# A change to a kernel

A Trainium2 kernel in Tile for eight cores. Each change is traced through the code before it is run; then its result is given, and at the end why.

## The inputs

From the reference program:

~~~python
kernel_name = 'mk_adaln_d1_jaxref_r8_dfd153'
~~~

The reference program's inputs, by name, type and shape, before any split over the cores:

~~~text
L0_attn_hidden_states: bfloat16 [2, 2048, 128]
L0_attn_Wq: bfloat16 [128, 128]
L0_attn_bq: bfloat16 [128]
L0_attn_Wk: bfloat16 [128, 128]
L0_attn_bk: bfloat16 [128]
L0_attn_Wv: bfloat16 [128, 128]
L0_attn_bv: bfloat16 [128]
L0_attn_Wo: bfloat16 [128, 128]
L0_attn_bo: bfloat16 [128]
L0_attn_Wtq: bfloat16 [2, 128]
L0_attn_btq: bfloat16 [2]
L0_attn_Wfq: bfloat16 [128, 2]
L0_attn_bfq: bfloat16 [128]
L0_ffn_router_w: bfloat16 [16, 128]
L0_ffn_bias: bfloat16 [16]
L0_ffn_gate_w: bfloat16 [16, 128, 128]
L0_ffn_up_w: bfloat16 [16, 128, 128]
L0_ffn_down_w: bfloat16 [16, 128, 128]
L0_ffn_sh_gate_w: bfloat16 [128, 256]
L0_ffn_sh_up_w: bfloat16 [128, 256]
L0_ffn_sh_down_w: bfloat16 [256, 128]
L0_c: bfloat16 [2, 128]
L0_wmod: bfloat16 [128, 768]
~~~

## The kernel

This version passes the check below. Parts that the changes do not touch are left out, as marked.

~~~python
import numpy as np
import ml_dtypes
import concourse.bass as bass
import concourse.tile as tile
from concourse import mybir
F32 = mybir.dt.float32
BF = mybir.dt.bfloat16
FH = mybir.dt.float16
I32 = mybir.dt.int32
ALU = mybir.AluOpType
ACT = mybir.ActivationFunctionType
AX = mybir.AxisListType
P = 128
NTOK = 2048
CAUSAL = 2.0 ** 40
STEEP = 2.0 ** 60
WEDGE = 2.0 ** -12
L_MIN = 1.0e-28
L_MAX = 1.0e28
def input_shard_spec():
    return {
        "L0_attn_hidden_states": ("core_a", None, None),
        "L0_c": ("core_a", None),
    }
# ... lines 25 to 37 stand in the diff
    return np.repeat(tri * 1e-30, P, axis=0).astype(np.float32)
def kernel(tc, ins, outs):
    nc = tc.nc
    V, S, G, T, SY = nc.vector, nc.scalar, nc.gpsimd, nc.tensor, nc.sync
    out = outs[0]
    mk_dram = nc.inline_tensor(_const_masks(), name="cst_mk")
    sel_dram = nc.inline_tensor(_const_sel(), name="cst_sel")
    tri_dram = nc.inline_tensor(_const_tri(), name="cst_tri")
    with (
        tc.tile_pool(name="sb", bufs=1) as sb,
        tc.tile_pool(name="wk", bufs=2) as wk,
        tc.tile_pool(name="ps", bufs=1, space=bass.MemoryType.PSUM) as ps,
    ):
        def st(name, shape, dt=F32):
            return sb.tile(shape, dt, name=name)
        NB = {"S": 3, "D": 2, "c": 2, "m": 1}
        def pt(tag, shape=(P, 512), dt=F32):
            return ps.tile(list(shape), dt, tag=tag, name="ps_" + tag, bufs=NB[tag])
        x_sb = st("x_sb", [P, 4, 4, P], BF)
# ... lines 57 to 90 stand in the diff
        SY.dma_start(out=bofq[:, 0, :], in_=ins["L0_attn_bo"][:].partition_broadcast(P))
        SY.dma_start(out=bofq[:, 1, :], in_=ins["L0_attn_bfq"][:].partition_broadcast(P))
        rw = st("rw", [16, P], BF)
        SY.dma_start(out=rw[:], in_=ins["L0_ffn_router_w"][:, :])
        ebias = st("ebias", [P, 16], BF)
        SY.dma_start(out=ebias[:], in_=ins["L0_ffn_bias"][:].partition_broadcast(P))
        tri = st("tri", [P, 16])
        SY.dma_start(out=tri[:], in_=tri_dram[:])
        gw = st("gw", [P, 18, P], BF)
        uw = st("uw", [P, 18, P], BF)
        dw = st("dw", [P, 18, P], BF)
        SY.dma_start(out=gw[:, 16:18, :], in_=ins["L0_ffn_sh_gate_w"][:].rearrange("d (e f) -> d e f", e=2))
        SY.dma_start(out=uw[:, 16:18, :], in_=ins["L0_ffn_sh_up_w"][:].rearrange("d (e f) -> d e f", e=2))
        SY.dma_start(out=dw[:, 16:18, :], in_=ins["L0_ffn_sh_down_w"][:].rearrange("(e f) d -> f e d", e=2))
# ... lines 105 to 156 stand in the diff
            for r in range(4):
                T.transpose(tp[:, r], x_sb[:, s, r], ident)
# ... lines 159 to 185 stand in the diff
        mw = pt("m")
        T.matmul(mw[:, 0:2], lhsT=onesN[:], rhs=w32[:], start=True, stop=True)
        modA = pt("c")
        for i in range(2):
            T.matmul(modA[:, 0:384], lhsT=cs2[:, i:i + 1].broadcast_to([P, P]), rhs=wmod[:, 0:384], start=i == 0,
# ... lines 191 to 213 stand in the diff
        sm = st("sm", [P, 16])
# ... lines 215 to 363 stand in the diff
        BT = st("BT", [P, P + 1])
# ... lines 365 to 370 stand in the diff
            mod_g = modA[:, 2 * P:4 * P].rearrange("p (k d) -> p k d", k=2)
            S.activation(out=gab[:], in_=mod_g, func=ACT.Abs, scale=2.0)
# ... lines 373 to 453 stand in the diff
                if s <= 2 * h:
                    g += [(s, (0, 1), 0, 256), (s, (2, 3), 0, 256)]
                else:
                    g += [(s, (0, 1, 2, 3), P, P)]
            return g
        def scores(h, grp):
            s, rr, q0, w = grp
            n = len(rr)
            qs_ = slice(256 * h + q0, 256 * h + q0 + w)
            diag = s >= 2 * h
            dp = pt("D", (P, n, w))
            for k, r in enumerate(rr):
                T.matmul(dp[:, k], lhsT=fkT[:, s], rhs=fqz[:, r, qs_], start=k == 0,
                         stop=(k == n - 1 and not diag), skip_group_check=True)
            if diag:
                T.matmul(dp[:, :, 0:P], lhsT=ident, rhs=cmask[:, rr[0]:rr[-1] + 1], start=False, stop=True,
                         skip_group_check=True)
            sp = pt("S", (P, n, w))
            for k, r in enumerate(rr):
                T.matmul(sp[:, k], lhsT=xT[:, s, r], rhs=GT[:, qs_], start=k == 0, stop=False, skip_group_check=True)
            return dp, sp
        def wedge(h, grp):
            s, rr, q0, w = grp
            n = len(rr)
            qs_ = slice(256 * h + q0, 256 * h + q0 + w)
            m1 = wk.tile([P, n, w], BF, tag="m1", name="m1", bufs=3)
            m2 = wk.tile([P, n, w], BF, tag="m2", name="m2", bufs=3)
            for k, r in enumerate(rr):
                t = 4 * s + r
                E = G if k % 2 == 1 else V
                E.tensor_scalar(out=m1[:, k], in0=ab[:, 0, qs_], scalar1=F[:, t, 3:4], scalar2=STEEP,
                                op0=ALU.is_gt, op1=ALU.mult)
            for k, r in enumerate(rr):
                t = 4 * s + r
                V.scalar_tensor_tensor(out=m2[:, k], in0=ab[:, 1, qs_], scalar=F[:, t, 4:5], in1=m1[:, k],
                                       op0=ALU.is_lt, op1=ALU.mult)
            return m2
# ... lines 491 to 497 stand in the diff
            T.matmul(sp[:], lhsT=negI[:], rhs=rl_[:], start=False, stop=True, skip_group_check=True)
        def weights(grp, sp):
            s, rr, q0, w = grp
            ex = wk.tile([P, len(rr), w], BF, tag="ex", name="ex", bufs=3)
            for k, r in enumerate(rr):
                S.activation(out=ex[:, k], in_=sp[:, k], func=ACT.Exp, scale=ms[:, 4 * s + r, 1:2])
            return ex
        def values(grp, ex, ctx, first, last):
            s, rr, q0, w = grp
            for k, r in enumerate(rr):
# ... lines 508 to 510 left out
        def advance(gen, n=1):
            for _ in range(n):
                if gen is not None:
                    next(gen, None)
        x1 = st("x1", [P, 4, P])
        lsum = st("lsum", [P, 4])
        h2T = st("h2T", [P, 512], FH)
# ... lines 518 to 520 left out
        def post(h):
            sl = slice(2 * h, 2 * h + 2)
            cols = slice(256 * h, 256 * h + 256)
            def tt(name, shape, dt=F32):
                return wk.tile(shape, dt, name=name, tag=name, bufs=2)
            ap = pt("m", (P, 2, P + 1))
# ... lines 527 to 529 left out
            yield
            rl = tt("rl2", [P, 2])
            V.reciprocal(out=rl[:], in_=ap[:, :, P])
            for i in range(2):
                V.scalar_tensor_tensor(out=x1[:, 2 * h + i], in0=ap[:, i, 0:P], scalar=rl[:, i:i + 1],
                                       in1=xc[:, 2 * h + i], op0=ALU.mult, op1=ALU.add)
            G.tensor_copy(out=lsum[:, sl], in_=rl[:])
# ... lines 537 to 544 left out
            G.tensor_tensor(out=rs2[:], in0=rs2[:], in1=half4[:, 0:2], op=ALU.pow)
            xh2 = tt("xh2", [P, 2, P], FH)
            for i in range(2):
                V.tensor_scalar(out=xh2[:, i], in0=x1[:, 2 * h + i], scalar1=mv2[:, i, 0:1], scalar2=rs2[:, i:i + 1],
                                op0=ALU.subtract, op1=ALU.mult)
            yield
            yield
            yield
            tp2 = pt("m", (P, 2, P), FH)
            for i in range(2):
                T.transpose(tp2[:, i], xh2[:, i], ident_h[:])
            V.tensor_scalar(out=h2T[:, cols], in0=tp2[:].rearrange("p s i -> p (s i)"), scalar1=cb1_c[:],
                            scalar2=sb_c, op0=ALU.mult, op1=ALU.add)
            yield
            mr = pt("m", (P, 2, 16))
            for i in range(2):
                c0 = 256 * h + P * i
                T.matmul(mr[:, i], lhsT=h2T[:, c0:c0 + P], rhs=rwT[:], start=True, stop=True)
            sc = tt("sc", [P, 2, 16])
            S.activation(out=sc[:], in_=mr[:], func=ACT.Tanh, scale=0.5)
            yield
            V.tensor_scalar(out=sc[:], in0=sc[:], scalar1=0.5, scalar2=0.5, op0=ALU.mult, op1=ALU.add)
            ss = tt("ss", [P, 2, 16])
            V.tensor_tensor(out=ss[:], in0=sc[:], in1=ebias[:].unsqueeze(1).broadcast_to([P, 2, 16]), op=ALU.add)
# ... lines 569 to 581 left out
            yield
# ... lines 583 to 585 left out
            V.tensor_tensor(out=g4, in0=gv.unsqueeze(2).broadcast_to([P, 2, 4, 4]),
                            in1=gv.unsqueeze(3).broadcast_to([P, 2, 4, 4]), op=ALU.subtract)
            V.tensor_tensor(out=gt[:], in0=gt[:], in1=tri[:].unsqueeze(1).broadcast_to([P, 2, 16]), op=ALU.add)
            V.tensor_scalar(out=gt[:], in0=gt[:], scalar1=0.0, scalar2=None, op0=ALU.is_gt)
            rk = tt("rk", [P, 8])
            V.tensor_reduce(out=rk[:], in_=gt[:].rearrange("p s (a b) -> p (s a) b", a=4), axis=AX.X, op=ALU.add)
            gm = tt("gm", [P, 8])
            V.tensor_scalar(out=gm[:], in0=rk[:], scalar1=1.5, scalar2=None, op0=ALU.is_lt)
            yield
            mk = tt("mk", [P, 2, 16])
            V.scalar_tensor_tensor(out=mk[:].rearrange("p s (g k) -> p (s g) k", k=4),
                                   in0=ss[:].rearrange("p s (g k) -> p (s g) k", k=4), scalar=1.0,
                                   in1=gm[:].unsqueeze(2).broadcast_to([P, 8, 4]), op0=ALU.add, op1=ALU.mult)
# ... lines 599 to 607 left out
            yield
            tw = tt("tw", [P, 2])
            V.tensor_reduce(out=tw[:], in_=gsel[:], axis=AX.X, op=ALU.add)
            V.tensor_scalar(out=tw[:], in0=tw[:], scalar1=1e-20, scalar2=None, op0=ALU.add)
            V.reciprocal(out=tw[:], in_=tw[:])
            cmb = tt("cmb", [P, 2, 16], BF)
            V.scalar_tensor_tensor(out=cmb[:], in0=gsel[:], scalar=2.5, in1=tw[:].unsqueeze(2).broadcast_to([P, 2, 16]),
                                   op0=ALU.mult, op1=ALU.mult)
            yield
            tpc = pt("m", (16, 2, P), BF)
            for i in range(2):
                T.transpose(tpc[:, i], cmb[:, i], ident)
            V.tensor_copy(out=cmT[:, cols], in_=tpc[:].rearrange("e s i -> e (s i)"))
            SY.dma_start(out=scr[h], in_=cmT[:, cols])
            for q in range(2):
                SY.dma_start(out=cbc[:, h, 8 * q:8 * q + 8, :].rearrange("p e t -> p (e t)"),
# ... lines 624 to 628 left out
        def up_half(n):
            h, k = units[n]
            tsl = slice(256 * h, 256 * h + 256)
            hp = pt("S", (P, 2, 256))
            up = pt("D", (P, 2, 256))
            for j in range(2):
                T.matmul(hp[:, j], lhsT=gw[:, 2 * k + j], rhs=h2T[:, tsl], start=True, stop=True)
            for j in range(2):
                T.matmul(up[:, j], lhsT=uw[:, 2 * k + j], rhs=h2T[:, tsl], start=True, stop=True)
            sl_ = wk.tile([P, 2, 256], BF, tag="sl", name="sl", bufs=3)
            S.activation(out=sl_[:], in_=hp[:], func=ACT.Silu)
# ... lines 640 to 651 stand in the diff
            h, k = units[n]
            if k == 8:
                yps[h] = pt("c", (P, 2, P))
            yp = yps[h]
            g = hid.pop(n)
            for j in range(2):
                for i in range(2):
                    T.matmul(yp[:, i], lhsT=g[:, j, P * i:P * i + P], rhs=dw[:, 2 * k + j],
                             start=(k == 8 and j == 0 and i == 0), stop=(k == 7 and j == 1),
                             skip_group_check=True)
            if k == 7:
                yg = wk.tile([P, 2, P], F32, tag="yg", name="yg", bufs=2)
                V.tensor_tensor(out=yg[:], in0=yp[:], in1=gb_r.unsqueeze(1).broadcast_to([P, 2, P]), op=ALU.mult)
                V.tensor_tensor(out=mine[:, 2 * h:2 * h + 2], in0=yg[:], in1=x1[:, 2 * h:2 * h + 2], op=ALU.add)
        every = [st("every%d" % q, [P, 8, P], BF) for q in range(4)]
        ov = out.rearrange("a (s p c) d -> p a s c d", s=4, p=P)
        def exchange(h):
            ev = [every[2 * h], every[2 * h + 1]]
            with tc.collective(replica_groups=[list(range(8))], shared_outs=[e[:] for e in ev], sems=1) as col:
                (recv,) = col.sems
                inc = 0
                for i in range(2):
                    inc += col.remote_dma_broadcast_einops(ev[i][:], mine[:, 2 * h + i], remote_sem=recv,
                                                           repeat="R p d -> S p R d")
# ... lines 676 to 683 stand in the diff
        ctx, dps, sps, m2s, exs = {}, {}, {}, {}, {}
        posts = None
        side = None
        def attention_step(i):
            nonlocal posts
            if 0 <= i - 3 < NG:
                h, g = seq[i - 3]
                first = i - 3 in (0, nA)
                last = i - 3 in (nA - 1, NG - 1)
                if first:
                    ctx[h] = pt("c", (P, 256))
                values(g, exs.pop(i - 3), ctx[h], first, last)
            if i < NG:
                h, g = seq[i]
                dps[i], sps[i] = scores(h, g)
                m2s[i] = wedge(h, g)
            if 0 <= i - 1 < NG:
                rl_ = distance(seq[i - 1][1], dps.pop(i - 1))
                penal(sps[i - 1], rl_, m2s.pop(i - 1))
            if 0 <= i - 2 < NG:
                exs[i - 2] = weights(seq[i - 2][1], sps.pop(i - 2))
# ... lines 705 to 736 stand in the diff
~~~

## The check

Each version is built for the chip and then run in the instruction-level simulator with its race detector on. The run must end, and the outputs must be finite and agree with the reference within bounds. A version can fail by a data race, a semaphore race, a deadlock, NaN or inf, wrong values, a read of memory that it has not written, or a refusal by the build. The simulator fills memory that was never written with NaN and refuses most reads of bytes that still belong to an earlier tile. Tile gives a tile its slot at its first write; tiles of one tag take their slots in the order in which the code first writes them, while other ready work may be reordered; a deadlock over slots is found when the kernel is built.

## Change 1, to the kernel above

~~~diff
--- before.py
+++ after.py
@@ -25,13 +25,13 @@
 def _const_masks():
     p = np.arange(P)
     diff = p[:, None] - p[None, :]
-    incl = np.where(diff > 0, CAUSAL, 0.0)
-    strict = np.where(diff >= 0, CAUSAL, 0.0)
+    incl = np.where(diff > 0, -0.5 * CAUSAL, 0.0)
+    strict = np.where(diff >= 0, -0.5 * CAUSAL, 0.0)
     return np.concatenate([incl] * 4 + [strict] * 3, axis=1).astype(ml_dtypes.bfloat16)
 def _const_sel():
     sel = np.zeros((P, 2, P), np.float32)
     for i in range(2):
-        sel[[10 + i, 12 + i, 14 + i], i, :] = 1.0
+        sel[[3 + i, 8 + i, 10 + i], i, :] = 1.0
     return sel.reshape(P, 2 * P).astype(ml_dtypes.bfloat16)
 def _const_tri():
     tri = (np.arange(4)[:, None] > np.arange(4)[None, :]).astype(np.float32).reshape(1, 16)
@@ -57,34 +57,30 @@
         xv = ins["L0_attn_hidden_states"][:].rearrange("b (s p r) d -> (b p) s r d", s=4, p=P)
         c_col = st("c_col", [P, 1], BF)
         wmod = st("wmod", [P, 6 * P], BF)
+        tq = st("tq", [P, 2], BF)
+        SY.dma_start(out=x_sb[:, 0], in_=xv[:, 0])
         SY.dma_start(out=c_col[:], in_=ins["L0_c"][:].rearrange("a d -> d a"))
-        SY.dma_start(out=x_sb[:, 0:2], in_=xv[:, 0:2])
+        SY.dma_start(out=x_sb[:, 1], in_=xv[:, 1])
         SY.dma_start(out=wmod[:], in_=ins["L0_wmod"][:, :])
         SY.dma_start(out=x_sb[:, 2:4], in_=xv[:, 2:4])
+        SY.dma_start(out=tq[:], in_=ins["L0_attn_Wtq"][:].rearrange("q d -> d q"))
         Wq = st("Wq", [P, P], BF)
         Wk = st("Wk", [P, P], BF)
         Wv = st("Wv", [P, P], BF)
         Wo = st("Wo", [P, P], BF)
-        tq = st("tq", [P, 2], BF)
         bcol = st("bcol", [P, 2], BF)
-        ident_t = st("ident_t", [P, P], BF)
-        ident = ident_t[:]
-        G.memset(ident_t[:], 0.0)
-        G.affine_select(out=ident_t[:], in_=ident_t[:], pattern=[[-1, P]], base=0, channel_multiplier=1,
-                        compare_op=ALU.not_equal, fill=1.0)
-        G.dma_start(out=tq[:], in_=ins["L0_attn_Wtq"][:].rearrange("q d -> d q"))
-        G.dma_start(out=Wk[:], in_=ins["L0_attn_Wk"][:, :])
-        G.dma_start(out=Wq[:], in_=ins["L0_attn_Wq"][:, :])
-        G.dma_start(out=bcol[:, 0:1], in_=ins["L0_attn_bq"][:].unsqueeze(1))
+        SY.dma_start(out=Wq[:], in_=ins["L0_attn_Wq"][:, :])
+        SY.dma_start(out=Wk[:], in_=ins["L0_attn_Wk"][:, :])
+        sel = st("sel", [P, 2, P], BF)
+        SY.dma_start(out=sel[:].rearrange("p k q -> p (k q)"), in_=sel_dram[:])
+        SY.dma_start(out=bcol[:, 0:1], in_=ins["L0_attn_bq"][:].unsqueeze(1))
         mtab = st("mtab", [P, 7, P], BF)
         SY.dma_start(out=mtab[:].rearrange("p k q -> p (k q)"), in_=mk_dram[:])
-        sel = st("sel", [P, 2, P], BF)
-        SY.dma_start(out=sel[:].rearrange("p k q -> p (k q)"), in_=sel_dram[:])
-        SY.dma_start(out=Wv[:], in_=ins["L0_attn_Wv"][:, :])
-        SY.dma_start(out=Wo[:], in_=ins["L0_attn_Wo"][:, :])
-        SY.dma_start(out=bcol[:, 1:2], in_=ins["L0_attn_bv"][:].unsqueeze(1))
         btq = st("btq", [P, 2], BF)
         SY.dma_start(out=btq[:], in_=ins["L0_attn_btq"][:].partition_broadcast(P))
+        SY.dma_start(out=Wo[:], in_=ins["L0_attn_Wo"][:, :])
+        SY.dma_start(out=Wv[:], in_=ins["L0_attn_Wv"][:, :])
+        SY.dma_start(out=bcol[:, 1:2], in_=ins["L0_attn_bv"][:].unsqueeze(1))
         wf_rows = st("wf_rows", [2, P], BF)
         SY.dma_start(out=wf_rows[:], in_=ins["L0_attn_Wfq"][:].rearrange("d q -> q d"))
         bofq = st("bofq", [P, 2, P], BF)
@@ -105,52 +101,70 @@
         SY.dma_start(out=gw[:, 0:16, :], in_=ins["L0_ffn_gate_w"][:].rearrange("e d f -> d e f"))
         SY.dma_start(out=uw[:, 0:16, :], in_=ins["L0_ffn_up_w"][:].rearrange("e d f -> d e f"))
         SY.dma_start(out=dw[:, 0:16, :], in_=ins["L0_ffn_down_w"][:].rearrange("e f d -> f e d"))
-        onesN = st("onesN", [P, P])
-        G.memset(onesN[:], 1.0 / NTOK)
-        fq = st("fq", [P, 4, 32], BF)
-        G.memset(fq[:], 0.0)
-        G.memset(fq[:, :, 2:3], 1.0)
-        G.memset(fq[:, :, 7:8], 1.0)
-        fk = st("fk", [P, 16, 32], BF)
-        G.memset(fk[:], 0.0)
-        G.memset(fk[:, :, 8:10], 1.0)
-        half4 = st("half4", [P, 4])
-        G.memset(half4[:], -0.5)
-        ones1 = st("ones1", [1, P])
-        G.memset(ones1[:], 1.0)
-        xf = x_sb[:].rearrange("p s r d -> p (s r) d")
-        z0 = st("z0", [P, 16, P], FH)
-        z = st("z", [P, 16, P], FH)
-        for s in range(2):
-            ts_ = slice(4 * s, 4 * s + 4)
-            G.tensor_tensor(out=z0[:, ts_], in0=xf[:, ts_],
-                            in1=xf[:, ts_, P - 1:P].broadcast_to([P, 4, P]), op=ALU.subtract)
-        fqz = st("fqz", [P, 4, 512], BF)
-        G.memset(fqz[:], 0.0)
-        order = {mybir.EngineType.PE, mybir.EngineType.Activation, mybir.EngineType.DVE}
-        prologue = tc.manual_schedule(engines=order)
-        prologue.__enter__()
+        order = {mybir.EngineType.PE, mybir.EngineType.Activation, mybir.EngineType.DVE, mybir.EngineType.Pool}
+        manual = tc.manual_schedule(engines=order)
+        manual.__enter__()
         cc = V.partition_id() % 4
         epsb = st("epsb", [P, 4])
         V.memset(epsb[:], 1e-5)
         eps1 = st("eps1", [P, 1])
         V.tensor_copy(out=eps1[:], in_=epsb[:, bass.ds(cc, 1)])
+        ident_t = st("ident_t", [P, P], BF)
+        ident = ident_t[:]
+        G.memset(ident_t[:], 0.0)
+        G.affine_select(out=ident_t[:], in_=ident_t[:], pattern=[[-1, P]], base=0, channel_multiplier=1,
+                        compare_op=ALU.not_equal, fill=1.0)
+        onesN = st("onesN", [P, P])
+        G.memset(onesN[:], 1.0 / NTOK)
+        ident_h = st("ident_h", [P, P], FH)
+        G.tensor_copy(out=ident_h[:], in_=ident)
+        fq = st("fq", [P, 4, 32], BF)
+        G.memset(fq[:], 0.0)
+        G.memset(fq[:, :, 14:16], 1.0)
+        fk = st("fk", [P, 16, 32], BF)
+        G.memset(fk[:], 0.0)
+        G.memset(fk[:, :, 2:3], 1.0)
+        G.memset(fk[:, :, 7:8], 1.0)
+        half4 = st("half4", [P, 4])
+        G.memset(half4[:], -0.5)
+        xf = x_sb[:].rearrange("p s r d -> p (s r) d")
+        z0 = st("z0", [P, 16, P], FH)
+        z = st("z", [P, 16, P], FH)
+        def z0_slab(s):
+            ts_ = slice(4 * s, 4 * s + 4)
+            G.tensor_tensor(out=z0[:, ts_], in0=xf[:, ts_],
+                            in1=xf[:, ts_, P - 1:P].broadcast_to([P, 4, P]), op=ALU.subtract)
+        def z_slab(s):
+            ts_ = slice(4 * s, 4 * s + 4)
+            G.tensor_tensor(out=z[:, ts_], in0=z0[:, ts_], in1=ms[:, ts_, 1:2].broadcast_to([P, 4, P]), op=ALU.mult)
+            G.memset(z[:, ts_, P - 1:P], 1.0)
+        z0_slab(0)
+        negI = st("negI", [P, P], BF)
+        G.tensor_scalar(out=negI[:], in0=ident, scalar1=-1.0, scalar2=None, op0=ALU.mult)
+        fqz = st("fqz", [P, 4, 512], BF)
+        G.memset(fqz[:], 0.0)
         ce = st("ce", [P, 1])
         S.activation(out=ce[:], in_=c_col[:], func=ACT.Exp, scale=-1.0)
         warm = st("warm", [P, 1])
         S.activation(out=warm[:], in_=ce[:], func=ACT.Sqrt)
-        ce1 = st("ce1", [P, 1])
-        V.tensor_scalar(out=ce1[:], in0=ce[:], scalar1=1.0, scalar2=None, op0=ALU.add)
-        V.reciprocal(out=ce1[:], in_=ce1[:])
-        cs = st("cs", [P, 1])
-        V.tensor_tensor(out=cs[:], in0=ce1[:], in1=c_col[:], op=ALU.mult)
-        cs2 = st("cs2", [P, 2], BF)
-        V.tensor_copy(out=cs2[:, 0:1], in_=cs[:])
-        V.tensor_tensor(out=cs2[:, 1:2], in0=cs[:], in1=cs2[:, 0:1], op=ALU.subtract)
         bst = st("bst", [P, 16, 6])
         def stats(t0, t1):
             for t in range(t0, t1):
                 V.bn_stats(out=bst[:, t], in_=xf[:, t])
+        stats(0, 1)
+        ce1 = st("ce1", [P, 1])
+        V.tensor_scalar(out=ce1[:], in0=ce[:], scalar1=1.0, scalar2=None, op0=ALU.add)
+        stats(1, 2)
+        V.reciprocal(out=ce1[:], in_=ce1[:])
+        stats(2, 3)
+        cs = st("cs", [P, 1])
+        V.tensor_tensor(out=cs[:], in0=ce1[:], in1=c_col[:], op=ALU.mult)
+        stats(3, 4)
+        cs2 = st("cs2", [P, 2], BF)
+        V.tensor_copy(out=cs2[:, 0:1], in_=cs[:])
+        stats(4, 5)
+        V.tensor_tensor(out=cs2[:, 1:2], in0=cs[:], in1=cs2[:, 0:1], op=ALU.subtract)
+        stats(5, 8)
         xT = st("xT", [P, 4, 4, P], BF)
         def transp(s):
             tp = pt("S" if s < 3 else "D", (P, 4, P), BF)
@@ -159,27 +173,21 @@
             return tp
         tps = [transp(0), transp(1)]
         modC = pt("m")
-        for n, k in enumerate((0, 1, 3, 4)):
+        for n, k in enumerate((1, 0, 3, 4)):
             for i in range(2):
                 T.matmul(modC[:, n:n + 1], lhsT=wmod[:, k * P:(k + 1) * P], rhs=cs2[:, i:i + 1],
                          start=i == 0, stop=i == 1)
-        ident_h = st("ident_h", [P, P], FH)
-        S.copy(out=ident_h[:], in_=ident)
-        negI = st("negI", [P, P], BF)
-        S.activation(out=negI[:], in_=ident, func=ACT.Copy, scale=-1.0)
-        stats(0, 5)
         S.copy(out=xT[:, 0], in_=tps[0][:])
         S.copy(out=xT[:, 1], in_=tps[1][:])
         mcol = st("mcol", [P, 4])
         V.tensor_copy(out=mcol[:], in_=modC[:, 0:4])
-        sa_c = mcol[:, 0:1]
+        sa_c = mcol[:, 1:2]
         sb_c = mcol[:, 2:3]
-        stats(5, 6)
+        stats(8, 9)
         ca1_c = st("ca1_c", [P, 1])
-        V.tensor_scalar(out=ca1_c[:], in0=mcol[:, 1:2], scalar1=1.0, scalar2=None, op0=ALU.add)
+        V.tensor_scalar(out=ca1_c[:], in0=mcol[:, 0:1], scalar1=1.0, scalar2=None, op0=ALU.add)
         cb1_c = st("cb1_c", [P, 1])
         V.tensor_scalar(out=cb1_c[:], in0=mcol[:, 3:4], scalar1=1.0, scalar2=None, op0=ALU.add)
-        stats(6, 7)
         w32 = st("w32", [P, 2])
         V.tensor_scalar(out=w32[:], in0=tq[:], scalar1=ca1_c[:], scalar2=None, op0=ALU.mult)
         tps += [transp(2), transp(3)]
@@ -191,23 +199,30 @@
                      stop=False, skip_group_check=True)
             T.matmul(modA[:, 384:512], lhsT=cs2[:, i:i + 1].broadcast_to([P, P]), rhs=wmod[:, 640:768], start=False,
                      stop=i == 1, skip_group_check=True)
+        z0_slab(1)
+        Wq32 = st("Wq32", [P, P])
+        G.tensor_copy(out=Wq32[:], in_=Wq[:])
+        z0_slab(2)
+        z0_slab(3)
         ca1_r = st("ca1_r", [P, P])
         S.copy(out=xT[:, 2], in_=tps[2][:])
         S.copy(out=xT[:, 3], in_=tps[3][:])
         S.activation(out=ca1_r[:], in_=modA[:, P:2 * P], func=ACT.Identity, bias=1.0)
-        stats(7, 10)
+        stats(9, 11)
         whl = st("whl", [P, 2, 2], FH)
         V.scalar_tensor_tensor(out=w32[:], in0=mw[:, 0:2], scalar=-float(NTOK) / P, in1=w32[:], op0=ALU.mult,
                                op1=ALU.add)
-        stats(10, 11)
+        stats(11, 12)
         V.tensor_copy(out=whl[:, 0], in_=w32[:])
-        stats(11, 12)
+        stats(12, 13)
         V.tensor_tensor(out=whl[:, 1], in0=w32[:], in1=whl[:, 0], op=ALU.subtract)
-        stats(12, 16)
-        mq = pt("D", (P, 16, 2))
+        stats(13, 15)
+        x_own = st("x_own", [P, 4, P], BF)
+        V.tensor_copy(out=x_own[:].unsqueeze(2), in_=x_sb[:, :, bass.ds(cc, 1), :])
+        stats(15, 16)
+        mq = pt("D", (P, 16, 2, 2))
         for t in range(16):
-            for i in range(2):
-                T.matmul(mq[:, t], lhsT=xT[:, t // 4, t % 4], rhs=whl[:, i], start=i == 0, stop=i == 1)
+            T.matmul(mq[:, t], lhsT=xT[:, t // 4, t % 4], rhs=whl[:], start=True, stop=True)
         ms = st("ms", [P, 16, 2])
         dm = st("dm", [P, 16])
         vs = st("vs", [P, 16])
@@ -215,149 +230,134 @@
         V.tensor_tensor(out=dm[:], in0=bst[:, :, 1], in1=bst[:, :, 4], op=ALU.subtract)
         V.tensor_tensor(out=vs[:], in0=bst[:, :, 2], in1=bst[:, :, 5], op=ALU.add)
         V.scalar_tensor_tensor(out=dm[:], in0=dm[:], scalar=32.0, in1=dm[:], op0=ALU.mult, op1=ALU.mult)
-        V.tensor_tensor(out=sm[:], in0=bst[:, :, 1], in1=bst[:, :, 4], op=ALU.add)
+        G.tensor_tensor(out=sm[:], in0=bst[:, :, 1], in1=bst[:, :, 4], op=ALU.add)
         V.tensor_tensor(out=vs[:], in0=vs[:], in1=dm[:], op=ALU.add)
-        V.tensor_scalar(out=ms[:, :, 0], in0=sm[:], scalar1=0.5, scalar2=None, op0=ALU.mult)
+        G.tensor_scalar(out=ms[:, :, 0], in0=sm[:], scalar1=0.5, scalar2=None, op0=ALU.mult)
         sd = st("sd", [P, 16])
         S.activation(out=sd[:], in_=vs[:], func=ACT.Sqrt, scale=1.0 / P, bias=eps1[:])
         wks = st("wks", [P, P])
         wsum = st("wsum", [P, 1])
+        mqs = st("mqs", [P, 16, 2])
+        V.tensor_reduce(out=mqs[:], in_=mq[:].rearrange("p t i k -> p t k i"), axis=AX.X, op=ALU.add)
         V.scalar_tensor_tensor(out=wks[:], in0=ca1_r[:], scalar=float(P) ** -0.5, in1=Wk[:], op0=ALU.mult,
                                op1=ALU.mult, accum_out=wsum[:])
-        Wq32 = st("Wq32", [P, P])
-        S.copy(out=Wq32[:], in_=Wq[:])
         V.reciprocal(out=ms[:, :, 1], in_=sd[:])
+        qa = st("qa", [P, 16, 2])
+        V.tensor_tensor(out=qa[:], in0=mqs[:], in1=ms[:, :, 1:2].broadcast_to([P, 16, 2]), op=ALU.mult)
         V.tensor_scalar(out=wsum[:], in0=wsum[:], scalar1=1.0 / P, scalar2=None, op0=ALU.mult)
-        qa = st("qa", [P, 16, 2])
-        V.tensor_tensor(out=qa[:], in0=mq[:], in1=ms[:, :, 1:2].broadcast_to([P, 16, 2]), op=ALU.mult)
-        V.tensor_scalar(out=wks[:], in0=wks[:], scalar1=wsum[:], scalar2=None, op0=ALU.subtract)
         mm = pt("D", (P, 16, 2))
         T.matmul(mm[:], lhsT=onesN[:], rhs=qa[:], start=True, stop=True)
+        V.tensor_scalar(out=wks[:], in0=wks[:], scalar1=wsum[:], scalar2=None, op0=ALU.subtract)
         mA = pt("m")
         T.matmul(mA[:, 0:P], lhsT=Wq32[:], rhs=wks[:], start=True, stop=True)
-        x_own = st("x_own", [P, 4, P], BF)
-        V.tensor_copy(out=x_own[:].unsqueeze(2), in_=x_sb[:, :, bass.ds(cc, 1), :])
+        mean = st("mean", [P, 2])
+        V.tensor_reduce(out=mean[:], in_=mm[:].rearrange("p t k -> p k t"), axis=AX.X, op=ALU.add)
         mso = st("mso", [P, 4, 2])
         V.tensor_copy(out=mso[:].unsqueeze(2),
                       in_=ms[:].rearrange("p (s r) k -> p s r k", s=4)[:, :, bass.ds(cc, 1), :])
-        mean = st("mean", [P, 2])
-        V.tensor_reduce(out=mean[:], in_=mm[:].rearrange("p t k -> p k t"), axis=AX.X, op=ALU.add)
-        xo = st("xo", [P, 4, P], FH)
-        def own_norm(s):
-            V.tensor_scalar(out=xo[:, s], in0=x_own[:, s], scalar1=mso[:, s, 0:1], scalar2=mso[:, s, 1:2],
-                            op0=ALU.subtract, op1=ALU.mult)
-        own_norm(0)
+        nmr = st("nmr", [P, 4])
+        G.tensor_tensor(out=nmr[:], in0=mso[:, :, 0], in1=mso[:, :, 1], op=ALU.mult)
+        G.tensor_scalar(out=nmr[:], in0=nmr[:], scalar1=-1.0, scalar2=None, op0=ALU.mult)
         F = st("F", [P, 16, 5])
+        m4 = st("m4", [P, 16, 4])
         V.tensor_tensor(out=F[:, :, 0:2], in0=qa[:], in1=mean[:].unsqueeze(1).broadcast_to([P, 16, 2]),
                         op=ALU.subtract)
+        V.scalar_tensor_tensor(out=m4[:, :, 0:2], in0=F[:, :, 0:2], scalar=-0.5, in1=F[:, :, 0:2], op0=ALU.mult,
+                               op1=ALU.mult)
+        V.scalar_tensor_tensor(out=F[:, :, 3], in0=F[:, :, 0], scalar=-WEDGE, in1=F[:, :, 1], op0=ALU.mult,
+                               op1=ALU.add)
+        V.tensor_tensor(out=F[:, :, 2], in0=m4[:, :, 0], in1=m4[:, :, 1], op=ALU.add)
+        V.scalar_tensor_tensor(out=F[:, :, 4], in0=F[:, :, 0], scalar=WEDGE, in1=F[:, :, 1], op0=ALU.mult,
+                               op1=ALU.add)
+        Fo = st("Fo", [P, 4, 5])
+        V.tensor_copy(out=Fo[:].unsqueeze(2),
+                      in_=F[:].rearrange("p (s r) k -> p s r k", s=4)[:, :, bass.ds(cc, 1), :])
+        G.tensor_copy(out=fk[:, :, 0:2], in_=F[:, :, 0:2])
+        G.tensor_copy(out=fk[:, :, 14:15], in_=F[:, :, 2:3])
+        G.tensor_tensor(out=fk[:, :, 12:14], in0=F[:, :, 0:2], in1=fk[:, :, 0:2], op=ALU.subtract)
+        G.tensor_copy(out=fk[:, :, 5:7], in_=F[:, :, 0:2])
+        G.tensor_tensor(out=fk[:, :, 15:16], in0=F[:, :, 2:3], in1=fk[:, :, 14:15], op=ALU.subtract)
+        fmid = st("fmid", [P, 4, 5])
+        V.tensor_copy(out=fq[:, :, 0:5], in_=Fo[:])
+        V.tensor_tensor(out=m4[:, :, 2], in0=F[:, :, 0], in1=F[:, :, 1], op=ALU.mult)
+        V.tensor_tensor(out=fmid[:], in0=Fo[:], in1=fq[:, :, 0:5], op=ALU.subtract)
+        V.tensor_copy(out=fq[:, :, 12:14], in_=Fo[:, :, 0:2])
+        V.tensor_copy(out=fq[:, :, 5:10], in_=fmid[:])
+        V.tensor_tensor(out=m4[:, :, 3], in0=F[:, :, 2], in1=F[:, :, 2], op=ALU.mult)
+        V.tensor_tensor(out=fq[:, :, 10:12], in0=fmid[:, :, 3:5], in1=fq[:, :, 8:10], op=ALU.subtract)
+        fq4 = st("fq4", [P, 4, 4, 32], BF)
+        V.tensor_copy(out=fq4[:], in_=fq[:].unsqueeze(2).broadcast_to([P, 4, 4, 32]))
+        xo = st("xo", [P, 4, P], FH)
+        for s in range(4):
+            S.activation(out=xo[:, s], in_=x_own[:, s], func=ACT.Identity, scale=mso[:, s, 1:2], bias=nmr[:, s:s + 1])
         AT = st("AT", [P, P], FH)
         S.activation(out=AT[:], in_=mA[:, 0:P], func=ACT.Copy, scale=ca1_c[:])
         AT1 = st("AT1", [P, P])
         S.copy(out=AT1[:], in_=mA[:, 0:P])
-        own_norm(1)
-        m4 = st("m4", [P, 16, 4])
-        V.tensor_tensor(out=m4[:, :, 0:2], in0=F[:, :, 0:2], in1=F[:, :, 0:2], op=ALU.mult)
-        V.scalar_tensor_tensor(out=F[:, :, 3], in0=F[:, :, 0], scalar=-WEDGE, in1=F[:, :, 1], op0=ALU.mult,
-                               op1=ALU.add)
-        V.scalar_tensor_tensor(out=F[:, :, 4], in0=F[:, :, 0], scalar=WEDGE, in1=F[:, :, 1], op0=ALU.mult,
-                               op1=ALU.add)
-        V.tensor_tensor(out=F[:, :, 2], in0=m4[:, :, 0], in1=m4[:, :, 1], op=ALU.add)
-        V.tensor_tensor(out=m4[:, :, 2], in0=F[:, :, 0], in1=F[:, :, 1], op=ALU.mult)
-        V.tensor_copy(out=fk[:, :, 0:3], in_=F[:, :, 0:3])
-        V.tensor_tensor(out=m4[:, :, 3], in0=F[:, :, 2], in1=F[:, :, 2], op=ALU.mult)
-        Fo = st("Fo", [P, 4, 5])
-        V.tensor_copy(out=Fo[:].unsqueeze(2),
-                      in_=F[:].rearrange("p (s r) k -> p s r k", s=4)[:, :, bass.ds(cc, 1), :])
-        V.tensor_tensor(out=fk[:, :, 5:8], in0=F[:, :, 0:3], in1=fk[:, :, 0:3], op=ALU.subtract)
-        V.tensor_copy(out=fk[:, :, 3:5], in_=F[:, :, 0:2])
-        V.tensor_copy(out=fq[:, :, 10:12], in_=Fo[:, :, 3:5])
-        V.tensor_scalar(out=fq[:, :, 0:2], in0=Fo[:, :, 0:2], scalar1=-2.0, scalar2=None, op0=ALU.mult)
-        V.tensor_copy(out=fq[:, :, 8:9], in_=Fo[:, :, 2:3])
-        abr = st("abr", [P, 4, 2])
-        V.tensor_tensor(out=abr[:], in0=Fo[:, :, 3:5], in1=fq[:, :, 10:12], op=ALU.subtract)
-        V.scalar_tensor_tensor(out=fq[:, :, 3:5], in0=Fo[:, :, 0:2], scalar=-2.0, in1=fq[:, :, 0:2], op0=ALU.mult,
-                               op1=ALU.subtract)
-        V.tensor_scalar(out=fq[:, :, 5:7], in0=Fo[:, :, 0:2], scalar1=-2.0, scalar2=None, op0=ALU.mult)
-        V.tensor_copy(out=fq[:, :, 12:14], in_=abr[:])
-        V.tensor_tensor(out=fq[:, :, 9:10], in0=Fo[:, :, 2:3], in1=fq[:, :, 8:9], op=ALU.subtract)
-        V.tensor_tensor(out=fq[:, :, 14:16], in0=abr[:], in1=fq[:, :, 12:14], op=ALU.subtract)
-        fq4 = st("fq4", [P, 4, 4, 32], BF)
-        V.tensor_copy(out=fq4[:], in_=fq[:].unsqueeze(2).broadcast_to([P, 4, 4, 32]))
-        m4p = pt("m", (P, 16, 4))
-        T.matmul(m4p[:], lhsT=onesN[:], rhs=m4[:], start=True, stop=True)
+        tq32 = st("tq32", [P, 2])
+        G.tensor_copy(out=tq32[:], in_=tq[:])
+        bq32 = st("bq32", [P, 1])
+        G.tensor_copy(out=bq32[:], in_=bcol[:, 0:1])
+        z_slab(0)
         tpk = pt("D", (P, 4, P), BF)
-        for s in range(4):
-            T.transpose(tpk[:, s], fk[:, 4 * s:4 * s + 4, :].rearrange("p r k -> p (r k)"), ident)
         tpq = pt("D", (P, 512), BF)
         for s in range(4):
             T.transpose(tpq[:, P * s:P * s + P], fq4[:, s].rearrange("p g k -> p (g k)"), ident)
-        own_norm(2)
-        own_norm(3)
         tpx = pt("S", (P, 4, P), FH)
         for s in range(4):
             T.transpose(tpx[:, s], xo[:, s], ident_h[:])
-        e4 = st("e4", [P, 4])
-        V.tensor_reduce(out=e4[:], in_=m4p[:].rearrange("p t k -> p k t"), axis=AX.X, op=ALU.add)
-        ab = st("ab", [P, 2, 512])
-        def spread(r):
+        for s in range(4):
+            T.transpose(tpk[:, s], fk[:, 4 * s:4 * s + 4, :].rearrange("p r k -> p (r k)"), ident)
+        def spread(E, r):
             rg = slice(32 * r, 32 * r + 32)
-            S.copy(out=fqz[rg, r], in_=tpq[rg])
+            (E.copy if E is S else E.tensor_copy)(out=fqz[rg, r], in_=tpq[rg])
         def broadcast(i):
             bp_ = pt("S")
             T.matmul(bp_[:], lhsT=sel[:, i], rhs=fqz[:, 0], start=True, stop=True)
             return bp_
-        spread(0)
+        spread(V, 0)
         bps = [broadcast(0), broadcast(1)]
-        spread(1)
+        xoT = st("xoT", [P, 4, P], FH)
+        S.copy(out=xoT[:], in_=tpx[:])
+        spread(V, 1)
+        ab = st("ab", [P, 2, 512])
+        fkT = st("fkT", [P, 4, P], BF)
         S.copy(out=ab[:, 0], in_=bps[0][:])
-        fkT = st("fkT", [P, 4, P], BF)
         V.tensor_copy(out=fkT[:], in_=tpk[:])
+        m4p = pt("m", (P, 16, 4))
+        T.matmul(m4p[:], lhsT=onesN[:], rhs=m4[:], start=True, stop=True)
+        e4 = st("e4", [P, 4])
+        V.tensor_reduce(out=e4[:], in_=m4p[:].rearrange("p t k -> p k t"), axis=AX.X, op=ALU.add)
+        mG = pt("S")
+        T.matmul(mG[:], lhsT=AT[:], rhs=xoT[:].rearrange("p s i -> p (s i)"), start=True, stop=True)
         e1 = st("e1", [P, 1])
         V.tensor_tensor(out=e1[:], in0=e4[:, 0:1], in1=e4[:, 1:2], op=ALU.add)
-        q4 = st("q4", [P, 3])
-        q1 = st("q1", [P, 2])
-        V.scalar_tensor_tensor(out=q4[:], in0=e4[:, 0:3], scalar=4.0, in1=e4[:, 0:3], op0=ALU.mult, op1=ALU.mult,
-                               accum_out=q1[:, 0:1])
-        xoT = st("xoT", [P, 4, P], FH)
-        V.tensor_copy(out=xoT[:], in_=tpx[:])
-        V.scalar_tensor_tensor(out=q1[:, 1:2], in0=e1[:], scalar=-2.0, in1=e1[:], op0=ALU.mult, op1=ALU.mult)
+        ed = st("ed", [P, 2])
+        V.tensor_tensor(out=ed[:, 0:1], in0=e4[:, 0:1], in1=e4[:, 1:2], op=ALU.subtract)
         vv = st("vv", [P, 1])
-        V.scalar_tensor_tensor(out=vv[:], in0=e4[:, 3:4], scalar=2.0, in1=q1[:, 0:1], op0=ALU.mult, op1=ALU.add)
-        V.tensor_tensor(out=q4[:, 2:3], in0=q4[:, 2:3], in1=q1[:, 1:2], op=ALU.add)
+        V.tensor_tensor(out=vv[:], in0=e4[:, 2:3], in1=e4[:, 2:3], op=ALU.mult)
+        V.scalar_tensor_tensor(out=ed[:, 1:2], in0=ed[:, 0:1], scalar=ed[:, 0:1], in1=e4[:, 3:4], op0=ALU.mult,
+                               op1=ALU.add)
+        V.tensor_copy(out=ab[:, 1], in_=bps[1][:])
+        n2 = float(NTOK) ** 2
+        V.tensor_tensor(out=vv[:], in0=vv[:], in1=ed[:, 1:2], op=ALU.add)
+        V.tensor_scalar(out=vv[:], in0=vv[:], scalar1=8.0 * n2 / (n2 - 1.0), scalar2=1e-30, op0=ALU.mult, op1=ALU.max)
         e2s = st("e2s", [P, 1])
-        V.tensor_scalar(out=e2s[:], in0=e1[:], scalar1=-2.0 * STEEP, scalar2=None, op0=ALU.mult)
-        V.tensor_tensor(out=vv[:], in0=vv[:], in1=q4[:, 2:3], op=ALU.add)
-        bq32 = st("bq32", [P, 1])
-        V.tensor_copy(out=bq32[:], in_=bcol[:, 0:1])
-        n2 = float(NTOK) ** 2
-        V.tensor_scalar(out=vv[:], in0=vv[:], scalar1=n2 / (n2 - 1.0), scalar2=1e-30, op0=ALU.mult, op1=ALU.max)
-        V.tensor_copy(out=ab[:, 1], in_=bps[1][:])
+        V.tensor_scalar(out=e2s[:], in0=e1[:], scalar1=4.0 * STEEP, scalar2=None, op0=ALU.mult)
         sdt = st("sdt", [P, 1])
         S.activation(out=sdt[:], in_=vv[:], func=ACT.Sqrt)
         mg = pt("m")
         T.matmul(mg[:, 0:1], lhsT=AT1[:], rhs=sa_c, start=True, stop=False)
         T.matmul(mg[:, 0:1], lhsT=wks[:], rhs=bq32[:], start=False, stop=True)
-        mG = pt("S")
-        T.matmul(mG[:], lhsT=AT[:], rhs=xoT[:].rearrange("p s i -> p (s i)"), start=True, stop=True)
-        g0 = st("g0", [P, 1])
-        V.tensor_copy(out=g0[:], in_=mg[:, 0:1])
+        T.matmul(mg[:, 2:4], lhsT=sa_c.broadcast_to([P, P]), rhs=tq32[:], start=True, stop=True)
+        g0 = st("g0", [P, 4])
+        V.tensor_copy(out=g0[:], in_=mg[:, 0:4])
         nthr = st("nthr", [P, 1])
         V.scalar_tensor_tensor(out=nthr[:], in0=sdt[:], scalar=-1.25 * STEEP, in1=e2s[:], op0=ALU.mult, op1=ALU.add)
         GT = st("GT", [P, 512], FH)
-        S.activation(out=GT[:], in_=mG[:], func=ACT.Identity, bias=g0[:])
-        spread(2)
-        spread(3)
+        S.activation(out=GT[:], in_=mG[:], func=ACT.Identity, bias=g0[:, 0:1])
         cmask = st("cmask", [P, 4, P], BF)
         V.tensor_copy(out=cmask[:], in_=mtab[:, bass.ds(3 - cc, 4), :])
-        prologue.__exit__(None, None, None)
-        for s in range(2, 4):
-            ts_ = slice(4 * s, 4 * s + 4)
-            G.tensor_tensor(out=z0[:, ts_], in0=xf[:, ts_],
-                            in1=xf[:, ts_, P - 1:P].broadcast_to([P, 4, P]), op=ALU.subtract)
-        for s in range(4):
-            ts_ = slice(4 * s, 4 * s + 4)
-            G.tensor_tensor(out=z[:, ts_], in0=z0[:, ts_], in1=ms[:, ts_, 1:2].broadcast_to([P, 4, P]), op=ALU.mult)
-            G.memset(z[:, ts_, P - 1:P], 1.0)
         gab2 = st("gab2", [P, 2, P])
         ga_r = gab2[:, 0]
         gb_r = gab2[:, 1]
@@ -365,6 +365,14 @@
         xc = st("xc", [P, 4, P])
         rwT = st("rwT", [P, 16], BF)
         def output_side():
+            spread(S, 2)
+            spread(S, 3)
+            z_slab(1)
+            yield
+            tpo = pt("m", (P, P), BF)
+            T.transpose(tpo[:], Wo[:], ident)
+            WoT = st("WoT", [P, P], BF)
+            S.copy(out=WoT[:], in_=tpo[:])
             sa_r = st("sa_r", [P, P])
             S.copy(out=sa_r[:], in_=modA[:, 0:P])
             gab = st("gab", [P, 2, P])
@@ -373,81 +381,71 @@
             gsg = st("gsg", [P, 2, P])
             V.tensor_scalar(out=gsg[:], in0=mod_g, scalar1=0.0, scalar2=-0.5, op0=ALU.is_ge, op1=ALU.add)
             V.scalar_tensor_tensor(out=gab2[:], in0=gab[:], scalar=0.5, in1=gsg[:], op0=ALU.max, op1=ALU.mult)
-            yield
-            tpo = pt("m", (P, P), BF)
-            T.transpose(tpo[:], Wo[:], ident)
-            WoT = st("WoT", [P, P], BF)
-            S.copy(out=WoT[:], in_=tpo[:])
-            yield
-            mB = pt("m")
-            T.matmul(mB[:, 0:P], lhsT=Wv[:], rhs=WoT[:], start=True, stop=True)
-            BT0 = st("BT0", [P, P])
-            V.tensor_tensor(out=BT0[:], in0=mB[:, 0:P], in1=ga_r, op=ALU.mult)
-            BT1 = st("BT1", [P, P])
-            V.tensor_scalar(out=BT1[:], in0=BT0[:], scalar1=ca1_c[:], scalar2=None, op0=ALU.mult)
-            yield
             dropM = st("dropM", [P, P])
             G.tensor_scalar(out=dropM[:], in0=ident, scalar1=-1.0 / P, scalar2=None, op0=ALU.add)
             G.memset(dropM[:, P - 1:P], 0.0)
+            cq = st("cq", [P, 2])
+            G.tensor_tensor(out=cq[:], in0=g0[:, 2:4], in1=btq[:], op=ALU.add)
+            G.tensor_tensor(out=cq[:], in0=cq[:], in1=mean[:], op=ALU.add)
+            qo = st("qo", [P, 4, 2])
+            G.tensor_tensor(out=qo[:], in0=Fo[:, :, 0:2], in1=cq[:].unsqueeze(1).broadcast_to([P, 4, 2]), op=ALU.add)
+            qs = st("qs", [P, 4, 2])
+            G.tensor_tensor(out=qs[:], in0=qo[:], in1=qo[:], op=ALU.mult)
+            qn = st("qn", [P, 4])
+            G.tensor_tensor(out=qn[:], in0=qs[:, :, 0], in1=qs[:, :, 1], op=ALU.add)
+            G.tensor_scalar(out=qn[:], in0=qn[:], scalar1=1e-24, scalar2=None, op0=ALU.max)
+            G.tensor_tensor(out=qn[:], in0=qn[:], in1=half4[:], op=ALU.pow)
+            qr = st("qr", [P, 4, 2], BF)
+            G.tensor_tensor(out=qr[:], in0=qo[:], in1=qn[:].unsqueeze(2).broadcast_to([P, 4, 2]), op=ALU.mult)
+            z_slab(2)
+            yield
+            mB = pt("m")
+            T.matmul(mB[:, 0:P], lhsT=Wv[:], rhs=WoT[:], start=True, stop=True)
+            mBs = st("mBs", [P, P])
+            S.copy(out=mBs[:], in_=mB[:, 0:P])
+            dg0 = st("dg0", [P, P])
+            G.tensor_tensor(out=dg0[:], in0=ca1_r[:], in1=ga_r, op=ALU.mult)
+            dg = st("dg", [P, P], FH)
+            G.tensor_tensor(out=dg[:], in0=dg0[:], in1=ident, op=ALU.mult)
+            t1 = st("t1", [P, P])
+            G.tensor_tensor(out=t1[:], in0=sa_r[:], in1=bofq[:, 0], op=ALU.add)
+            t2 = st("t2", [P, P])
+            G.tensor_scalar(out=t2[:], in0=bofq[:, 1], scalar1=0.1, scalar2=None, op0=ALU.mult)
+            G.tensor_tensor(out=t1[:], in0=t1[:], in1=t2[:], op=ALU.add)
+            yield
+            BT1 = st("BT1", [P, P])
+            V.scalar_tensor_tensor(out=BT1[:], in0=mBs[:], scalar=ca1_c[:], in1=ga_r, op0=ALU.mult, op1=ALU.mult)
+            cps = pt("m")
+            T.matmul(cps[:, 0:P], lhsT=bcol[:, 1:2].broadcast_to([P, P]), rhs=WoT[:], start=True, stop=False)
+            T.matmul(cps[:, 0:P], lhsT=sa_c.broadcast_to([P, P]), rhs=mBs[:], start=False, stop=True)
+            crow = st("crow", [P, P])
+            V.tensor_tensor(out=crow[:], in0=cps[:, 0:P], in1=t1[:], op=ALU.add)
+            z_slab(3)
+            yield
             mB2 = pt("m")
             T.matmul(mB2[:, 0:P], lhsT=dropM[:], rhs=BT1[:], start=True, stop=True)
             S.copy(out=BT[:, 0:P], in_=mB2[:, 0:P])
             V.tensor_copy(out=BT[:, P:P + 1], in_=ident_t[:, P - 1:P])
-            yield
-            mc1 = pt("m")
-            T.matmul(mc1[0:1, 0:P], lhsT=bcol[:, 1:2], rhs=WoT[:], start=True, stop=True)
-            crow = st("crow", [1, P])
-            V.tensor_tensor(out=crow[:], in0=mc1[0:1, 0:P], in1=bofq[0:1, 0, :], op=ALU.add)
-            V.scalar_tensor_tensor(out=crow[:], in0=bofq[0:1, 1, :], scalar=0.1, in1=crow[:], op0=ALU.mult, op1=ALU.add)
-            V.tensor_tensor(out=crow[:], in0=crow[:], in1=sa_r[0:1], op=ALU.add)
-            V.tensor_tensor(out=crow[:], in0=crow[:], in1=gab2[0:1, 0], op=ALU.mult)
-            yield
-            mc2 = pt("m")
-            T.matmul(mc2[0:1, 0:P], lhsT=sa_c, rhs=BT0[:], start=True, stop=True)
-            V.tensor_tensor(out=crow[:], in0=crow[:], in1=mc2[0:1, 0:P], op=ALU.add)
-            dg = st("dg", [P, P], FH)
-            dg0 = st("dg0", [P, P])
-            G.tensor_tensor(out=dg0[:], in0=ca1_r[:], in1=ga_r, op=ALU.mult)
-            G.tensor_tensor(out=dg[:], in0=dg0[:], in1=ident, op=ALU.mult)
-            tq32 = st("tq32", [P, 2])
-            G.tensor_copy(out=tq32[:], in_=tq[:])
-            sa_b = st("sa_b", [P, P])
-            G.tensor_copy(out=sa_b[:], in_=sa_c.broadcast_to([P, P]))
-            yield
-            mw2 = pt("m")
-            T.matmul(mw2[:, 0:2], lhsT=sa_b[:], rhs=tq32[:], start=True, stop=True)
-            cq = st("cq", [P, 2])
-            V.tensor_tensor(out=cq[:], in0=mw2[:, 0:2], in1=btq[:], op=ALU.add)
-            V.tensor_tensor(out=cq[:], in0=cq[:], in1=mean[:], op=ALU.add)
-            qo = st("qo", [P, 4, 2])
-            V.tensor_tensor(out=qo[:], in0=Fo[:, :, 0:2], in1=cq[:].unsqueeze(1).broadcast_to([P, 4, 2]), op=ALU.add)
-            qs = st("qs", [P, 4, 2])
-            V.tensor_tensor(out=qs[:], in0=qo[:], in1=qo[:], op=ALU.mult)
-            qn = st("qn", [P, 4])
-            V.tensor_tensor(out=qn[:], in0=qs[:, :, 0], in1=qs[:, :, 1], op=ALU.add)
-            V.tensor_scalar(out=qn[:], in0=qn[:], scalar1=1e-24, scalar2=None, op0=ALU.max)
-            G.tensor_tensor(out=qn[:], in0=qn[:], in1=half4[:], op=ALU.pow)
-            qr = st("qr", [P, 4, 2], BF)
-            V.tensor_tensor(out=qr[:], in0=qo[:], in1=qn[:].unsqueeze(2).broadcast_to([P, 4, 2]), op=ALU.mult)
+            V.tensor_tensor(out=crow[:], in0=crow[:], in1=ga_r, op=ALU.mult)
+            wfr = st("wfr", [2, P], BF)
+            V.scalar_tensor_tensor(out=wfr[:], in0=wf_rows[:], scalar=0.1, in1=gab2[0:2, 0], op0=ALU.mult, op1=ALU.mult)
             yield
             tpn = pt("m", (2, 4, P), BF)
             for s in range(4):
                 T.transpose(tpn[:, s], qr[:, s], ident)
             qrT = st("qrT", [2, 4, P], BF)
-            V.tensor_copy(out=qrT[:], in_=tpn[:])
-            wfr = st("wfr", [2, P], BF)
-            V.scalar_tensor_tensor(out=wfr[:], in0=wf_rows[:], scalar=0.1, in1=gab2[0:2, 0], op0=ALU.mult, op1=ALU.mult)
+            S.copy(out=qrT[:], in_=tpn[:])
+            xw = st("xw", [P, 4, P])
+            G.tensor_tensor(out=xw[:], in0=x_own[:], in1=crow[:].unsqueeze(1).broadcast_to([P, 4, P]), op=ALU.add)
             yield
             bp = pt("m", (P, 4, P))
             for s in range(4):
                 T.matmul(bp[:, s], lhsT=xoT[:, s], rhs=dg[:], start=True, stop=False)
-                T.matmul(bp[:, s], lhsT=qrT[:, s], rhs=wfr[:], start=False, stop=False)
-                T.matmul(bp[:, s], lhsT=ones1[:], rhs=crow[:], start=False, stop=True)
-            V.tensor_tensor(out=xc[:], in0=x_own[:], in1=bp[:], op=ALU.add)
-            yield
+                T.matmul(bp[:, s], lhsT=qrT[:, s], rhs=wfr[:], start=False, stop=True)
+            V.tensor_tensor(out=xc[:], in0=xw[:], in1=bp[:], op=ALU.add)
             tpr = pt("m", (P, 16), BF)
             T.transpose(tpr[:, 0:16], rw[:], ident[0:16, 0:16])
-            V.tensor_copy(out=rwT[:], in_=tpr[:, 0:16])
+            S.copy(out=rwT[:], in_=tpr[:, 0:16])
         def groups(h):
             g = []
             for s in range(2 * h + 2):
@@ -491,7 +489,7 @@
         def distance(grp, dp):
             s, rr, q0, w = grp
             rl_ = wk.tile([P, len(rr), w], BF, tag="rl", name="rl", bufs=3)
-            S.activation(out=rl_[:], in_=dp[:], func=ACT.Relu, scale=STEEP, bias=nthr[:])
+            S.activation(out=rl_[:], in_=dp[:], func=ACT.Relu, scale=-2.0 * STEEP, bias=nthr[:])
             return rl_
         def penal(sp, rl_, m2):
             T.matmul(sp[:], lhsT=negI[:], rhs=m2[:], start=False, stop=False, skip_group_check=True)
@@ -640,12 +638,13 @@
             g1 = wk.tile([P, 2, 256], BF, tag="g1", name="g1", bufs=12)
             V.tensor_tensor(out=g1[:], in0=up[:], in1=sl_[:], op=ALU.mult)
             hid[n] = g1
+        pool_units = ((0, 1, 3, 4, 6), (0, 3))
         def combine(n):
             h, k = units[n]
             if k == 8:
                 return
             g2 = wk.tile([P, 2, 256], BF, tag="g2", name="g2", bufs=6)
-            E = G if k % 2 == 0 else V
+            E = G if k in pool_units[h] else V
             E.tensor_tensor(out=g2[:], in0=hid[n][:], in1=cbc[:, h, 2 * k:2 * k + 2, :], op=ALU.mult)
             hid[n] = g2
         def down(n):
@@ -676,8 +675,7 @@
                 col.wait_inc(recv, inc, acquire=[e[:] for e in ev])
             for i in range(2):
                 for a in range(2):
-                    (SY, S)[i].dma_start(out=ov[:, a, 2 * h + i], in_=ev[i][:, 4 * a:4 * a + 4])
-        order2 = {mybir.EngineType.PE, mybir.EngineType.Activation}
+                    SY.dma_start(out=ov[:, a, 2 * h + i], in_=ev[i][:, 4 * a:4 * a + 4])
         seq = [(0, g) for g in groups(0)] + [(1, g) for g in groups(1)]
         nA = len(groups(0))
         NG = len(seq)
@@ -705,32 +703,30 @@
             if i - 3 in (nA - 1, NG - 1):
                 h = seq[i - 3][0]
                 S.copy(out=ctxs[:, h], in_=ctx[h][:])
-        with tc.manual_schedule(engines=order2):
-            side = output_side()
-            for i in range(NG + 3):
-                attention_step(i)
-                advance(side, 2 if i < 8 else 1)
-                if i == nA + 2:
-                    posts = post(0)
-                advance(posts)
-            for _ in range(20):
-                advance(posts)
-            postb = post(1)
-            lag = 5
-            for n in range(18 + lag):
-                if n < 18:
-                    up_half(n)
-                advance(postb)
-                if 0 <= n - 2 < 9:
-                    combine(n - 2)
-                if 0 <= n - lag < 9:
-                    down(n - lag)
-                if n - lag == 8:
-                    exchange(0)
-            for _ in range(20):
-                advance(postb)
-            for n in range(9, 18):
-                combine(n)
-            for n in range(9, 18):
-                down(n)
+        side = output_side()
+        for i in range(NG + 3):
+            advance(side, 2 if i == 1 else 1)
+            attention_step(i)
+            if i == NG + 1:
+                S.activation(out=warm[:], in_=warm[:], func=ACT.Silu)
+            if i == nA + 2:
+                posts = post(0)
+            advance(posts)
+        postb = post(1)
+        lag = 10
+        for n in range(18 + lag):
+            if n < 18:
+                up_half(n)
+            advance(posts)
+            advance(postb)
+            if 0 <= n - 8 < 9:
+                combine(n - 8)
+            if 0 <= n - lag < 9:
+                down(n - lag)
+            if n - lag == 8:
+                exchange(0)
+            if n > 17 and n - 9 < 18:
+                combine(n - 9)
+                down(n - 9)
+        manual.__exit__(None, None, None)
         exchange(1)
~~~

### Trace

1. Hunks in order.
 - Masks become `-0.5 * CAUSAL`; `sel` rows become 3+i, 8+i, 10+i.
 - Loads are reordered and moved to SY. `ones1` is dropped.
 - Pool joins one manual schedule that now runs to just before `exchange(1)`.
 - `fq`/`fk` get a new column layout; `z0_slab`/`z_slab` become functions; `stats` is interleaved.
 - `modC` column order is (1,0,3,4). `mq` grows to (P,16,2,2).
 - Moment algebra and `xo` on ScalarE change; `mg` gets columns 2:4 and `g0` becomes [P,4].
 - `output_side` is rewritten; `distance` scale is `-2.0 * STEEP`.
 - `pool_units`, lag 10, the FFN loop and the output DMA queue change.

2. Masks and distance. On the diagonal `dp` gets -2^39; times -2*2^60 this is +2^100, as before (2^40*2^60). `fq` 0:2 meets `fk` 0:2 (hi*hi), 2 meets 1.0, 5:7 meets hi k, 7 meets 1.0, 12:14 meets the low part of k, and 14:16 (ones) meets `fk` 14, 15 (hi and low of -½|k|²). Columns 3, 4 and 8..11 meet zeros. So `dp` = -½d², and the scale yields STEEP*d². Consistent.

3. `sel`: edge i lies in `fq` at 3+i (hi), 8+i (`fmid[...,3:5]` within 5:10) and 10+i (remainder). i=0 gives 3,8,10; i=1 gives 4,9,11. `fqz[:, 0]` is nonzero only in partitions 0..31 after `spread(V, 0)`, the rest is memset. Right rows.

4. Moments. With A, B, C and R for E a², E b², E ab and E|.|⁴, `e4` holds -½A, -½B, C, R/4. The old variance was 2R - 2(A+B)² + 4A² + 4B² + 8C² = 2R + 2(A-B)² + 8C². The new one is 8*(C² + ¼(A-B)² + R/4), which is equal. `e2s` = 4*STEEP*(-½(A+B)) equals the old -2*STEEP*(A+B). The algebra agrees.

5. `modC`: column 0 is k=1, feeding `ca1_c`; column 1 is k=0, feeding `sa_c`; 2 and 3 are unchanged. `mcol` copies 0:4 and all four columns are written. `mq[:, t]` takes 4 columns from `rhs=whl[:]`, each a single start/stop matmul; 16*4 = 64 fp32 fit a bank, and the reduce over i reads all 64. A later `start=True` clears bits, not data, by the Trainium skill's PSUM page. Both are covered.

6. PSUM slots under full program order: does a first write come before the last reader of the slot it needs?
 - D (2): tps[3], mq, mm, tpq, tpk. tpq needs mq, read by `mqs`; tpk needs mm, read by `mean`. The first two `dp` tiles need the slots of tpk, read by `fkT`, and tpq, whose last readers `spread(S, 2)` and `spread(S, 3)` run in side stage 1, advanced before `attention_step(0)`.
 - S (3): tpx, bps0, bps1, then mG, after `xoT` has read tpx.
 - m (1): modC, mw, mA, m4p, mg, tpo, mB, cps, mB2, tpn, bp, tpr; each reader is written before the next writer.
 No cycle appears.

7. Generators. groups(0) gives 3 and groups(1) gives 7 by the printed lines, so nA=3, NG=10 and i runs 0..12. Side stages: i=0 does 1, i=1 does 2 and 3, then 4, 5, 6, 7 at i=2..5. At i=5 stage 7 precedes the first `advance(posts)`. Posts gets 8 advances (i=5..12). The printed yields put `tpc` in stage 11 or later, thus n=2 or later. Postb writes `ap` at n=0 and reads it at n=1, so the one m slot is free by then. Yields in left-out lines would only move `tpc` later.

8. FFN loop. combine(n-8) handles units 0..8 at n=8..16, down(n-10) the same at n=10..18, exchange(0) at n=18, units 9..17 at n=18..26. `g1` holds at most 10 live tiles of 12 and `g2` at most about 3 of 6. `h2T` for h=1 is written at postb stage 5, n=4, before up_half(9). No slot is short.

9. Pool operands: `sm`, `ms`, `nmr`, `fk`, `cq`, `qo`, `dg0`, `t1` and `xw` read only SBUF tiles; `g0`, `mBs` and `sa_r` are SBUF copies of PSUM. The ban on PSUM for GpSimd, stated in the Trainium skill's PSUM page, is kept. `z_slab(0)` follows both writers of `ms`, and slab 3 is issued at i=2, before s=3 values.

10. `mg`. The writers are `T.matmul(mg[:, 0:1], ... start=True, stop=False)`, the second into `mg[:, 0:1]`, and `T.matmul(mg[:, 2:4], ... start=True, stop=True)`. Columns written: 0, 2, 3. The reader is `V.tensor_copy(out=g0[:], in_=mg[:, 0:4])`, over columns 0, 1, 2, 3. Who writes column 1? No matmul does; `mg = pt("m")` has no memset. The tag m has one slot, so the bank's previous tile is `m4p`, (P,16,4) = 64 columns, whose matmul filled column 1. Those four bytes per partition still belong to `m4p`, or are unwritten for `mg`.

11. Does a consumer matter? `g0[:, 0:1]` is the bias of `GT` and `g0[:, 2:4]` enters `cq`; column 1 of `g0` is unused, so output values would be right. The check, however, refuses the read itself, and it happens on every core at the first pass. The old line read `mg[:, 0:1]` only, so the hole is new.

12. Remaining places. `cps` accumulates two matmuls in one column range, first started, second not: sound. `xw + bp` carries the `crow` terms: (bv·Wo + sa·mBs + bo + 0.1*bfq + sa_r)*ga, as before. How the collective's Pool instructions sit in the manual order is not printed. SBUF growth is a few KiB and its total cannot be formed.

13. Weighing: algebra and slots hold; one certain fault stands, the copy of `mg[:, 0:4]` over an unwritten column 1, met in the prologue before attention begins. The forecast is a refused read of stale or unwritten PSUM.

Verdict before the run: it reads memory that it has not written, or goes out of bounds (chance of passing: 6 in 100).

### Result

The version read memory that it had not written, or went out of bounds.

~~~text
concourse.bass_interp.WorkerFailure: Worker process crashed during simulation: 1 (exit code 1), 2 (exit code 1), 3 (exit code 1), 4 (exit code 1), 5 (exit code 1), 6 (exit code 1), 7 (exit code 1), 8 (exit code 1)
Worker 1 raised RuntimeError: Attempt to read data for psum tensor ps_m_410 (id: 18) accessed memory that's potentially conflicting with
- ps_m_390 (line 55, id: 16)
(The other workers' errors are in this exception's `raised`, and on stderr.)
~~~

## Trying a fix

Step 10 already found this. `ps_m_410` is `mg`, made by `mg = pt("m")`, and `ps_m_390` is the earlier tile of tag m whose bytes column 1 still holds, `m4p` by that step's slot order. `g0[:]` copies `mg[:, 0:4]`, while the matmuls write columns 0, 2 and 3 only. Copying just those columns suffices.

~~~diff
--- before.py
+++ after.py
@@ -352,5 +352,6 @@
         T.matmul(mg[:, 2:4], lhsT=sa_c.broadcast_to([P, P]), rhs=tq32[:], start=True, stop=True)
         g0 = st("g0", [P, 4])
-        V.tensor_copy(out=g0[:], in_=mg[:, 0:4])
+        V.tensor_copy(out=g0[:, 0:1], in_=mg[:, 0:1])
+        V.tensor_copy(out=g0[:, 2:4], in_=mg[:, 2:4])
         nthr = st("nthr", [P, 1])
         V.scalar_tensor_tensor(out=nthr[:], in0=sdt[:], scalar=-1.25 * STEEP, in1=e2s[:], op0=ALU.mult, op1=ALU.add)
~~~

The two copies read columns 0 and 2:4, each written by a matmul of `mg`, and the only printed readers of `g0` take `g0[:, 0:1]` and `g0[:, 2:4]`. The `start=True` of columns 2:4 comes after column 0 has finished its group, so no partial sum is lost. One more Vector instruction adds no slot or space. The crash hid everything after the prologue: the long manual order with Pool around `exchange(0)`, and numerical bounds, remain the risk. Chance of passing: 77 in 100.

The patched version passed the check.

The run confirms the patch, though not on a chip. It cures the fault, since both copies read only columns that a matmul of `mg` has written. It adds no wait on another tile, gives up no part of the change and costs one more Vector instruction; column 1 of `g0` stays unwritten and unread. No other printed place shows the same gap. The pass also covers the long manual order and `exchange(0)`.

## Why change 1 failed

The deciding rule is the stated check: most reads of bytes that still belong to an earlier tile are refused, and the read of this copy is one. Before the change, `V.tensor_copy(out=g0[:], in_=mg[:, 0:1])` read just the column that both matmuls wrote.

On a chip (not run) the code shows only one unused value: the printed consumers take `g0[:, 0:1]` and `g0[:, 2:4]`. The old bytes would be copied and ignored, so only the checker objects.

The trace in hindsight. The forecast was right. Step 10 decided it by comparing written columns with copied ones, and step 11 rightly separated the refused read from the unharmed values. Recounted: 3 and 7 groups, eight advances of `posts`, at most 10 live `g1` tiles, and the variance identity all hold. Steps 7 and 8 lean partly on left-out lines of `post` and on the unprinted order of `units`; step 12 leaves the collective's Pool instructions and the SBUF total open. The patched version leaves these as they were and passed, so they do not fail this check.

To carry over. When a change packs several small matmul results into one PSUM tile and reads them with one copy, list the columns each matmul writes and compare them with the copied range. A gap whose bytes still belong to an earlier tile is refused even if its copied value is never used.
